# Building the first half of the one-hot selection matrix one visit ahead in the edge aggregation phases

A Trainium2 kernel in raw Bass, reviewed for correctness before it was run.

## The reference

~~~python
import numpy as np
import jax
import jax.numpy as jnp
def _softmax(x, axis=-1):
    return jax.nn.softmax(x, axis=axis)
def _gelu(x):
    return jax.nn.gelu(x, approximate=True)
def _silu(x):
    return jax.nn.silu(x)
def _sigmoid(x):
    return jax.nn.sigmoid(x)
def _layernorm(x, axis=-1, eps=1e-05):
    m = jnp.mean(x, axis=axis, keepdims=True)
    v = jnp.var(x, axis=axis, keepdims=True)
    return (x - m) / jnp.sqrt(v + eps)
def _scatter_add(tgt, idx, src, axis=0):
    return tgt.at[idx].add(src)
def _segment_sum(src, seg, n):
    return jax.ops.segment_sum(src, seg, n)
kernel_name = 'mk_gnn_resnorm_d2_gnn_r8_a71037'
def setup_inputs(seed: int=0):
    np.random.seed(seed)
    _w = jnp.asarray
    def _rec_inputs():
        import jax
        import jax.numpy as jnp
        _gk = jax.random.key(seed)
        x = -0.000202 + 1 * jax.random.normal(jax.random.fold_in(_gk, 1), (12500, 64), jnp.float32)
        src = jax.random.randint(jax.random.fold_in(_gk, 2), (400000,), 0, 12500, jnp.int32)
        dst = jnp.minimum((12500 * jax.random.uniform(jax.random.fold_in(_gk, 3), (400000,)) ** 2.0).astype(jnp.int32), 99999)
        _o = jnp.argsort(dst, stable=True)
        src = src[_o]
        dst = dst[_o]
        edge_attr_64 = -0.000129727 + 1.00004 * jax.random.normal(jax.random.fold_in(_gk, 12), (400000, 64), jnp.float32)
        return (x, src, dst, edge_attr_64)
    x, src, dst, edge_attr_64 = _rec_inputs()
    def _L0_gnn_setup():
        import jax, jax.numpy as jnp
        import numpy as np
        N_NODES = 12500
        def mean_aggregate(x, src, dst, num_nodes):
            msgs = x[src]
            summed = jax.ops.segment_sum(msgs, dst, num_segments=num_nodes)
            deg = jax.ops.segment_sum(jnp.ones((src.shape[0],), x.dtype), dst, num_segments=num_nodes)
            deg = jnp.maximum(deg, 1.0)
            return summed / deg[:, None]
        key = jax.random.key(seed)
        ks = jax.random.split(key, 8)
        F, H, C = (64, 16, 64)
        E = 125000
        x = jax.random.normal(ks[0], (N_NODES, F), dtype=jnp.float32)
        edge_index = jax.random.randint(ks[1], (2, E), 0, N_NODES, dtype=jnp.int64)
        s = 1.0 / np.sqrt(F)
        sh = 1.0 / np.sqrt(H)
        return {'x': x, 'edge_index': edge_index, 'W_lin': jax.random.normal(ks[2], (F, C), jnp.float32) * s, 'b_lin': jnp.zeros((C,), jnp.float32), 'W1_agg': jax.random.normal(ks[3], (C, H), jnp.float32) * s, 'W1_root': jax.random.normal(ks[4], (C, H), jnp.float32) * s, 'b1': jnp.zeros((H,), jnp.float32), 'W2_agg': jax.random.normal(ks[5], (H, C), jnp.float32) * sh, 'W2_root': jax.random.normal(ks[6], (H, C), jnp.float32) * sh, 'b2': jnp.zeros((C,), jnp.float32)}
    _L0_gnn_all = _L0_gnn_setup()
    _L0_gnn_in = {k: v for k, v in _L0_gnn_all.items() if k in ('W_lin', 'b_lin', 'W1_agg', 'W1_root', 'b1', 'W2_agg', 'W2_root', 'b2')}
    del _L0_gnn_all
    def _L1_gnn_setup():
        import jax, jax.numpy as jnp
        import numpy as np
        LOG2 = float(np.log(2.0))
        def ssp(x):
            return jax.nn.softplus(x) - LOG2
        V, E, F, EIN, H = (6250, 100000, 64, 64, 64)
        key = jax.random.key(seed)
        ks = jax.random.split(key, 16)
        def lin(k, out_d, in_d):
            bound = 1.0 / np.sqrt(in_d)
            k1, k2 = jax.random.split(k)
            W = jax.random.uniform(k1, (out_d, in_d), jnp.float32, -bound, bound)
            b = jax.random.uniform(k2, (out_d,), jnp.float32, -bound, bound)
            return (W, b)
        Wn, bn = lin(ks[0], H, F)
        We1, be1 = lin(ks[1], H, EIN)
        We2, be2 = lin(ks[2], H, H)
        Wc, bc = lin(ks[3], F, H)
        Wp, bp = lin(ks[4], F, F)
        return {'node_feats_in': jax.random.normal(ks[5], (V, F), jnp.float32), 'edge_feats': jax.random.normal(ks[6], (E, EIN), jnp.float32), 'src': jax.random.randint(ks[7], (E,), 0, V, jnp.int32), 'dst': jax.random.randint(ks[8], (E,), 0, V, jnp.int32), 'Wn': Wn, 'bn': bn, 'We1': We1, 'be1': be1, 'We2': We2, 'be2': be2, 'Wc': Wc, 'bc': bc, 'Wp': Wp, 'bp': bp}
    _L1_gnn_all = _L1_gnn_setup()
    _L1_gnn_in = {k: v for k, v in _L1_gnn_all.items() if k in ('Wn', 'bn', 'We1', 'be1', 'We2', 'be2', 'Wc', 'bc', 'Wp', 'bp')}
    del _L1_gnn_all
    return {'x': x, 'src': src, 'dst': dst, 'edge_attr_64': edge_attr_64, 'L0_gnn_W_lin': _L0_gnn_in['W_lin'], 'L0_gnn_b_lin': _L0_gnn_in['b_lin'], 'L0_gnn_W1_agg': _L0_gnn_in['W1_agg'], 'L0_gnn_W1_root': _L0_gnn_in['W1_root'], 'L0_gnn_b1': _L0_gnn_in['b1'], 'L0_gnn_W2_agg': _L0_gnn_in['W2_agg'], 'L0_gnn_W2_root': _L0_gnn_in['W2_root'], 'L0_gnn_b2': _L0_gnn_in['b2'], 'L1_gnn_Wn': _L1_gnn_in['Wn'], 'L1_gnn_bn': _L1_gnn_in['bn'], 'L1_gnn_We1': _L1_gnn_in['We1'], 'L1_gnn_be1': _L1_gnn_in['be1'], 'L1_gnn_We2': _L1_gnn_in['We2'], 'L1_gnn_be2': _L1_gnn_in['be2'], 'L1_gnn_Wc': _L1_gnn_in['Wc'], 'L1_gnn_bc': _L1_gnn_in['bc'], 'L1_gnn_Wp': _L1_gnn_in['Wp'], 'L1_gnn_bp': _L1_gnn_in['bp']}
def reference(x, src, dst, edge_attr_64, L0_gnn_W_lin, L0_gnn_b_lin, L0_gnn_W1_agg, L0_gnn_W1_root, L0_gnn_b1, L0_gnn_W2_agg, L0_gnn_W2_root, L0_gnn_b2, L1_gnn_Wn, L1_gnn_bn, L1_gnn_We1, L1_gnn_be1, L1_gnn_We2, L1_gnn_be2, L1_gnn_Wc, L1_gnn_bc, L1_gnn_Wp, L1_gnn_bp):
    import jax
    import jax.numpy as jnp
    def _L0_gnn_ref(x, edge_index, W_lin, b_lin, W1_agg, W1_root, b1, W2_agg, W2_root, b2):
        import jax, jax.numpy as jnp
        import numpy as np
        N_NODES = 12500
        def mean_aggregate(x, src, dst, num_nodes):
            msgs = x[src]
            summed = jax.ops.segment_sum(msgs, dst, num_segments=num_nodes)
            deg = jax.ops.segment_sum(jnp.ones((src.shape[0],), x.dtype), dst, num_segments=num_nodes)
            deg = jnp.maximum(deg, 1.0)
            return summed / deg[:, None]
        src, dst = (edge_index[0], edge_index[1])
        h = x @ W_lin + b_lin
        agg1 = mean_aggregate(h, src, dst, N_NODES)
        h = jnp.tanh(agg1 @ W1_agg + h @ W1_root + b1)
        agg2 = mean_aggregate(h, src, dst, N_NODES)
        out = jnp.tanh(agg2 @ W2_agg + h @ W2_root + b2)
        return out
    def _L1_gnn_ref(node_feats_in, edge_feats, src, dst, Wn, bn, We1, be1, We2, be2, Wc, bc, Wp, bp):
        import jax, jax.numpy as jnp
        import numpy as np
        LOG2 = float(np.log(2.0))
        def ssp(x):
            return jax.nn.softplus(x) - LOG2
        V = node_feats_in.shape[0]
        h = node_feats_in @ Wn.T + bn
        h_src = h[src]
        w = ssp(edge_feats @ We1.T + be1)
        w = ssp(w @ We2.T + be2)
        m = h_src * w
        agg = jax.ops.segment_sum(m, dst, num_segments=V)
        out = ssp(agg @ Wc.T + bc)
        return out @ Wp.T + bp
    edge_index = jnp.stack([src, dst])
    x = _layernorm(x + _L0_gnn_ref(x, edge_index, L0_gnn_W_lin, L0_gnn_b_lin, L0_gnn_W1_agg, L0_gnn_W1_root, L0_gnn_b1, L0_gnn_W2_agg, L0_gnn_W2_root, L0_gnn_b2), axis=-1)
    x = _layernorm(x + _L1_gnn_ref(x, edge_attr_64, src, dst, L1_gnn_Wn, L1_gnn_bn, L1_gnn_We1, L1_gnn_be1, L1_gnn_We2, L1_gnn_be2, L1_gnn_Wc, L1_gnn_bc, L1_gnn_Wp, L1_gnn_bp), axis=-1)
    return x
_drawn_inputs = setup_inputs
def setup_inputs(seed=0):
    import zlib
    import numpy as np
    out = dict(_drawn_inputs(seed))
    spreads = {'L0_gnn_b_lin': (0.0, 0.1), 'L0_gnn_b1': (0.0, 0.1), 'L0_gnn_b2': (0.0, 0.1)}
    factors = {'L1_gnn_be1': 5.555, 'L1_gnn_bc': 2.736}
    for name, (base, spread) in spreads.items():
        noise = np.random.default_rng([zlib.crc32(name.encode()), seed]).standard_normal(out[name].shape)
        drawn = base * np.exp(spread * noise) if base else spread * noise
        out[name] = jnp.asarray(drawn.astype(out[name].dtype))
    for name, factor in factors.items():
        out[name] = (out[name] * factor).astype(out[name].dtype)
    return out
~~~

## The kernel before

This version passed the check below.

Parts that the change does not touch are left out, as marked.

~~~python
import concourse.bass as bass
import concourse.mybir as mybir
from contextlib import ExitStack
F32 = mybir.dt.float32
I32 = mybir.dt.int32
ALU = mybir.AluOpType
ACT = mybir.ActivationFunctionType
AX = mybir.AxisListType
P = 128
V = 12500
E = 400000
F = 64
H = 16
LOG2 = 0.6931471805599453
EPS = 1e-5
SLOTS = 25
EB = P * SLOTS
NB = E // EB
PAIRS = (SLOTS + 1) // 2
HALVES = ((0, 13), (13, SLOTS))
GROUPS = ((0, 4), (4, 7), (7, 10), (10, 13))
NG = len(GROUPS)
WIN = 128
NW = -(-V // WIN)
VP = NW * WIN
SUB = 125
NSUB = 4
CH = SUB * NSUB
NC = V // CH
assert NB * EB == E and NC * CH == V
MSG0 = 48
ONES_AT = 32
def gnn_kernel(nc, x, src, dst, edge, W_lin, b_lin, W1_agg, W1_root, b1, W2_agg, W2_root, b2,
               WnT, bn, We1T, be1, We2T, be2, WcT, bc, WpT, bp, out):
    ctx = ExitStack()
    with ctx:
        def sb(name, shape, dt=F32):
            return ctx.enter_context(nc.sbuf_tensor(name, shape, dt))
        def pb(name, shape):
            return ctx.enter_context(nc.psum_tensor(name, shape, F32))
        def sem(name):
            return ctx.enter_context(nc.semaphore(name))
        p1_table = nc.dram_tensor("p1_table", (V, H), F32).ap()
        h1_table = nc.dram_tensor("h1_table", (V, H), F32).ap()
        hn_table = nc.dram_tensor("hn_table", (V, F), F32).ap()
        deg_dram = nc.dram_tensor("deg_dram", (2, VP), F32).ap()
        src_v = src.rearrange("(n p j) -> n p j", p=P, j=SLOTS)
        dst_v = dst.rearrange("(n p j) -> p n j", p=P, j=SLOTS)
        edge_v = edge.rearrange("(n p j) f -> n p (j f)", p=P, j=SLOTS)
        def chunks(t):
            return t.rearrange("(c s q) f -> c q s f", s=NSUB, q=SUB)
        out_v = chunks(out)
        x_all = x.rearrange("(t q) f -> q t f", q=SUB)
        X_PARTS = 5
        X_TILES = NC * NSUB // X_PARTS
        p1_v, h1_v, hn_v = chunks(p1_table), chunks(h1_table), chunks(hn_table)
        ident = sb("ident", [P, P])
        iota_i = sb("iota_i", [P, P], I32)
        iota_row = sb("iota_row", [P, WIN])
        win_base_i = sb("win_base_i", [P, NW], I32)
        win_base = sb("win_base", [P, NW])
        upto = sb("upto", [P, P])
        zeros = sb("zeros", [F, CH])
        ones_row = sb("ones_row", [1, P])
        ones_blk = sb("ones_blk", [F, P])
        w_lin = sb("w_lin", [F, F])
        w1a = sb("w1a", [F, H])
        w1r = sb("w1r", [F, H])
        w2a = sb("w2a", [H, F])
        w2r = sb("w2r", [H, F])
        wn = sb("wn", [F, F])
        wc = sb("wc", [F, 2 * F])
        wp = sb("wp", [F, F])
        we2 = sb("we2", [F, F])
        we1_2 = sb("we1_2", [P, P])
        we2_2 = sb("we2_2", [P, P])
        c_lin = sb("c_lin", [F, 1])
        c_b1 = sb("c_b1", [H, 1])
        c_be1 = sb("c_be1", [P, 1])
        n_be1 = sb("n_be1", [P, 1])
        c_bc = sb("c_bc", [F, 1])
        n_bc = sb("n_bc", [F, 1])
        bc_off = sb("bc_off", [F, 1])
        be1_off = sb("be1_off", [F, 1])
        be1_wide = sb("be1_wide", [F, P])
        r_b2 = sb("r_b2", [1, F])
        r_bn = sb("r_bn", [1, F])
        r_be2 = sb("r_be2", [1, F])
        r_bp = sb("r_bp", [1, F])
        be2_wide = sb("be2_wide", [P, 8 * F])
        dst_f = sb("dst_f", [P, NB, SLOTS])
        dst_ext = sb("dst_ext", [P, 2, NB])
        ext_t = sb("ext_t", [NB, 2])
        ext_i = sb("ext_i", [NB, 2], I32)
        win_lo = sb("win_lo", [NB, 1])
        win_hi = sb("win_hi", [NB, 1])
        win_n = sb("win_n", [NB, 1])
        win_row = sb("win_row", [1, NB])
        visits = sb("visits", [1, 3 * NB], I32)
        src_i = [sb(f"src_i{u}", [P, SLOTS], I32) for u in range(2)]
        hot = [sb(f"hot{h}", [P, b - a, WIN]) for h, (a, b) in enumerate(HALVES)]
        big = sb("big", [P, 2, SLOTS * F])
        rows = [big[:, u, :].rearrange("p (j f) -> p j f", f=F) for u in range(2)]
        msgs = [big[:, u, 0:SLOTS * MSG0].rearrange("p (j f) -> p j f", f=MSG0) for u in range(2)]
        acc = sb("acc", [F, VP])
        shared = sb("shared", [P, V])
        hT = shared[0:H, :]
        XE = (SLOTS + 1) * F
        x_e = [shared[:, u * XE:(u + 1) * XE] for u in range(2)]
        xT_e, lg1, s1, gate_e, lg2 = (shared[:, k * XE:(k + 1) * XE] for k in range(2, 7))
        x1 = sb("x1", [SUB, NC * NSUB, F])
        x_n = [sb(f"x_n{b}", [SUB, NSUB, F]) for b in range(2)]
        nT = [sb(f"nT{b}", [F, CH]) for b in range(2)]
        nT2 = [sb(f"nT2_{b}", [F, CH]) for b in range(2)]
        h_chunk = [sb(f"h_chunk{b}", [H, CH]) for b in range(2)]
        inv_deg = sb("inv_deg", [H, CH])
        deg_wide = sb("deg_wide", [P, NW])
        o_small = [sb(f"o_small{b}", [SUB, NSUB, H]) for b in range(2)]
        o_wide = [sb(f"o_wide{b}", [SUB, NSUB, F]) for b in range(2)]
# ... lines 120 to 130 left out
        dst_in = sem("dst_in")
        iotas = sem("iotas")
        consts = sem("consts")
        small = sem("small")
# ... lines 135 to 156 left out
        ALL_IN = 16 * (len(loads) + len(corners))
        def chunks_of(eng, *stages):
            lags = [lag for _, lag in stages]
            since = 2 * -(-(max(lags) + 2) // 2)
            to = NC - NC % 2
            def step(t, g=None):
                for stage, lag in stages:
                    if g is None and not 0 <= t - lag < NC:
                        continue
                    if g is None:
                        stage(t - lag, (t - lag) // 2, (t - lag) % 2)
                    else:
                        stage(2 * g + (t - lag), g + (t - lag) // 2, (t - lag) % 2)
            for t in range(since):
                step(t)
            with eng.Fori(since // 2, to // 2) as g:
                for b in range(2):
                    step(b, g)
            for t in range(to, NC + max(lags)):
                step(t)
        def later(c):
            return not isinstance(c, int) or c >= 2
        def wait_chunk(eng, signal, c):
            eng.wait_ge(signal, c + 1)
        def wait_freed(eng, signal, c):
            if later(c):
                eng.wait_ge(signal, c - 1)
        def wait_stored(eng, stores, c, g, b):
            if later(c):
                eng.wait_ge(stores[b], 16 * g)
        def all_stored(eng, stores):
            eng.wait_ge(stores[0], 16 * (NC - NC // 2))
            eng.wait_ge(stores[1], 16 * (NC // 2))
        def features(ps):
            return ps[0:SUB, 0:NSUB * F].rearrange("q (s f) -> q s f", f=F)
        with nc.Block() as block:
            @block.sync
            def _(sp):
                for k in range(X_PARTS):
                    sp.dma_start(x1[:, k * X_TILES:(k + 1) * X_TILES, :],
                                 x_all[:, k * X_TILES:(k + 1) * X_TILES, :]).then_inc(a_x_in, 16)
                    if k == 0:
                        sp.dma_start(dst_f[:, :, :].bitcast(I32), dst_v).then_inc(dst_in, 16)
                def store_p1(c, g, b):
                    wait_chunk(sp, a_out, c)
                    sp.dma_start(p1_v[c], o_small[b][:, :, :]).then_inc(a_store[b], 16)
                chunks_of(sp, (store_p1, 0))
                all_stored(sp, a_store)
            @block.gpsimd
            def _(pool):
                pool.memset(ident[:, :], 0.0)
                pool.memset(upto[:, :], 1.0)
                pool.memset(zeros[:, :], 0.0)
                pool.memset(ones_row[:, :], 1.0)
                pool.memset(ones_blk[:, :], 1.0)
                pool.memset(we1_2[:, :], 0.0)
                pool.memset(we2_2[:, :], 0.0)
                pool.iota(iota_i[:, :], pattern=[[1, WIN]], base=0, channel_multiplier=0)
                pool.iota(win_base_i[:, :], pattern=[[WIN, NW]], base=0, channel_multiplier=0).then_inc(iotas, 1)
                pool.wait_ge(iotas, 1)
                pool.affine_select(out=ident[:, :], in_=ident[:, :], compare_op=ALU.not_equal, fill=1.0,
                                   base=0, pattern=[[-1, P]], channel_multiplier=1)
                pool.affine_select(out=upto[:, :], in_=upto[:, :], compare_op=ALU.is_ge, fill=0.0,
                                   base=0, pattern=[[1, P]], channel_multiplier=-1)
                pool.memset(acc[:, :], 0.0)
                pool.memset(big[:, :, :], 1.0).then_inc(consts, 1)
                def x_chunk(c, g, b):
                    wait_freed(pool, a_xT_psum, c)
                    if later(c):
                        pool.sem_inc(waited, 1)
                    pool.tensor_copy(x_n[b][:, :, :], x1[:, bass.ds(c * NSUB, NSUB), :]).then_inc(a_x_chunk, 1)
                pool.wait_ge(a_x_in, 16 * X_PARTS)
                chunks_of(pool, (x_chunk, 0))
            @block.scalar
            def _(act):
                for tile, dram in loads:
                    act.dma_start(tile, dram).then_inc(weights_in, 16)
                act.wait_ge(iotas, 1)
                for tile, dram in corners:
                    act.dma_start(tile, dram).then_inc(weights_in, 16)
                act.wait_ge(weights_in, ALL_IN)
                def x_turned(c, g, b):
                    wait_chunk(act, a_xT_psum, c)
                    act.copy(nT[b][:, :], bank[b][0:F, 0:CH]).then_inc(a_xT, 1)
                def h0(c, g, b):
                    wait_chunk(act, a_h_psum, c)
                    wait_freed(act, a_p_psum, c)
                    act.activation(nT2[b][:, :], bank[2 + b][0:F, 0:CH], ACT.Identity,
                                   bias=c_lin[:, :]).then_inc(a_h, 1)
                chunks_of(act, (x_turned, 0), (h0, 1))
            @block.tensor
            def _(pe):
                pe.wait_ge(consts, 1)
                pe.wait_ge(weights_in, ALL_IN)
                def turn_x(c, g, b):
                    wait_chunk(pe, a_x_chunk, c)
                    pe.sem_inc(waited, 1)
                    for s in range(NSUB):
                        last = pe.transpose(bank[b][0:F, s * SUB:(s + 1) * SUB], x_n[b][:, s, :],
                                            ident[0:SUB, 0:SUB])
                    last.then_inc(a_xT_psum, 1)
                def h0(c, g, b):
                    wait_chunk(pe, a_xT, c)
                    pe.sem_inc(waited, 1)
                    pe.matmul(bank[2 + b][0:F, 0:CH], w_lin[:, :], nT[b][:, :], start=True,
                              stop=True).then_inc(a_h_psum, 1)
                def products(c, g, b):
                    wait_chunk(pe, a_h, c)
                    wait_freed(pe, a_out, c)
                    pe.sem_inc(waited, 1)
                    for s in range(NSUB):
                        pe.matmul(bank[4 + b][0:SUB, s * H:(s + 1) * H], nT2[b][:, s * SUB:(s + 1) * SUB],
                                  w1a[:, :], start=True, stop=True)
                    pe.matmul(bank[6 + b][0:H, 0:CH], w1r[:, :], nT2[b][:, :], start=True,
                              stop=True).then_inc(a_p_psum, 1)
                chunks_of(pe, (turn_x, 0), (h0, 1), (products, 2))
                pe.wait_ge(a_out, NC)
# ... lines 274 to 286 left out
            def _(dve):
                dve.wait_ge(iotas, 1)
                dve.tensor_copy(iota_row[:, :], iota_i[:, :])
                dve.tensor_copy(win_base[:, :], win_base_i[:, :])
                dve.wait_ge(weights_in, ALL_IN)
                dve.wait_ge(consts, 1)
# ... lines 293 to 298 left out
                dve.wait_ge(dst_in, 16)
                dve.tensor_copy(dst_f[:, :, :], dst_f[:, :, :].bitcast(I32))
                dve.drain()
                dve.tensor_reduce(dst_ext[:, 0, :], dst_f[:, :, :], AX.X, ALU.min)
                dve.tensor_reduce(dst_ext[:, 1, :], dst_f[:, :, :], AX.X, ALU.max).then_inc(small, 1)
                def out_p1(c, g, b):
                    wait_chunk(dve, a_p_psum, c)
                    wait_stored(dve, a_store, c, g, b)
                    dve.tensor_scalar(hT[:, bass.ds(c * CH, CH)], bank[6 + b][0:H, 0:CH], c_b1[:, :], None, ALU.add)
                    dve.tensor_copy(o_small[b][:, :, :],
                                    bank[4 + b][0:SUB, 0:NSUB * H].rearrange("q (s f) -> q s f", f=H)).then_inc(a_out, 1)
# ... lines 310 to 315 left out
                dve.drain()
                dve.tensor_single_scalar(ext_i[:, :], ext_i[:, :], WIN.bit_length() - 1, ALU.arith_shift_right)
                dve.drain()
                dve.tensor_copy(win_lo[:, :], ext_i[:, 0:1])
                dve.tensor_copy(win_hi[:, :], ext_i[:, 1:2])
                dve.drain()
                dve.scalar_tensor_tensor(win_n[:, :], win_hi[:, :], 1.0, win_lo[:, :], ALU.add,
                                         ALU.subtract).then_inc(ext_sb, 1)
                dve.wait_ge(visit_psum, 1)
                dve.tensor_copy(win_row[:, :], bank[5][0:1, NB:2 * NB])
                dve.tensor_copy(visits[:, NB:2 * NB], bank[5][0:1, 0:NB])
                dve.tensor_copy(visits[:, 2 * NB:3 * NB], bank[5][0:1, 2 * NB:3 * NB])
                dve.drain()
                dve.tensor_tensor(visits[:, 0:NB], bank[5][0:1, 0:NB], win_row[:, :], ALU.subtract)
                dve.wait_ge(be2_psum, 1)
                for k in range(8):
                    dve.tensor_copy(be2_wide[:, k * F:(k + 1) * F], bank[6][:, 0:F])
        def windows(eng, n, with_first):
            since = eng.value_load(visits[0:1, bass.ds(n, 1)], min_val=0, max_val=NB * NW - 1)
            to = eng.value_load(visits[0:1, bass.ds(n + NB, 1)], min_val=1, max_val=NB * NW)
            if not with_first:
                return since, to, None
            first = eng.value_load(visits[0:1, bass.ds(n + 2 * NB, 1)], min_val=0, max_val=NW - 1)
            return since, to, first
        def edge_phase(tag, table, buf, width, cols, with_edges):
            idx_in = [sem(f"{tag}_idx_in{u}") for u in range(2)]
            gathered = [sem(f"{tag}_gathered{u}") for u in range(2)]
            block_used = sem(f"{tag}_block_used")
            hot_made = [sem(f"{tag}_hot_made{h}") for h in range(2)]
            hot_used = [sem(f"{tag}_hot_used{h}") for h in range(2)]
            acc_added = sem(f"{tag}_acc_added")
            sums = bank[7]
# ... lines 348 to 368 left out
            with nc.Block() as block:
# ... lines 370 to 386 left out
                    body(NB - 2, NB // 2 - 1, 1, last=True)
                    body(NB - 1, NB // 2, 0, last=True)
                @block.gpsimd
                def _(pool):
                    def body(n, g, u):
                        pool.wait_ge(block_used, n + 1)
                        pool.wait_ge(idx_in[u], 16 * (g + 1))
                        pool.sem_inc(waited, 1)
                        for j in range(SLOTS):
                            pool.indirect_dma_start(
                                buf[u][:, j, 0:width], None, table,
                                bass.IndirectOffsetOnAxis(ap=src_i[u][:, j:j + 1], axis=0),
                            ).then_inc(gathered[u], 16)
                    blocks(pool, body)
                @block.tensor
                def _(pe):
                    pe.sem_inc(block_used, 2)
                    if with_edges:
                        pe.sem_inc(e_used, 2)
                    pe.sem_inc(hot_used[0], 1)
                    pe.sem_inc(hot_used[1], 1)
                    def transposes(n, g, u, q):
                        if q == 0:
                            pe.wait_ge(e_in[u], 16 * (g + 1))
                        a, b = GROUPS[q]
                        for k in range(a, b):
                            last = pe.transpose(pX[q % 2][:, (k - a) * P:(k - a + 1) * P],
                                                x_e[u][:, k * P:(k + 1) * P], ident[:, :])
                        last.then_inc(xT_psum, 1)
                        if q == NG - 1:
                            pe.wait_ge(xT_psum, NG * n + NG)
                            pe.sem_inc(e_used, 1)
                    def first_layer(n, g, u):
                        transposes(n, g, u, 0)
                        for q in range(NG):
                            if q + 1 < NG:
                                transposes(n, g, u, q + 1)
                            cs, w = cols_of(q)
                            pe.wait_ge(xT_made, NG * n + q + 1)
                            pe.wait_ge(u_made, NG * n + q + 1)
                            pe.matmul(pZ[q][:, 0:w], we1_2[:, :], xT_e[:, cs], start=True,
                                      stop=True).then_inc(z1_psum, 1)
                    def second_layer(n):
                        for q, (a, b) in enumerate(GROUPS):
                            pe.wait_ge(s1_made, NG * n + q + 1)
                            for k in range(a, b):
                                last = pe.matmul(pZ[q][:, (k - a) * P:(k - a + 1) * P], s1[:, k * P:(k + 1) * P],
                                                 we2_2[:, :], start=True, stop=True)
                            last.then_inc(z2_psum, 1)
                    def add_up(n, g, u):
                        if with_edges:
                            pe.wait_ge(gated, n + 1)
                        else:
                            pe.wait_ge(gathered[u], 16 * SLOTS * (g + 1))
                        since, to, _ = windows(pe, n, False)
                        with pe.Fori(since, to) as visit:
                            pe.wait_ge(acc_added, visit + 1)
                            for h, (a, b) in enumerate(HALVES):
                                pe.wait_ge(hot_made[h], visit + 1)
                                for j in range(a, b):
                                    last = pe.matmul(sums[0:cols, 0:WIN], buf[u][:, j, 0:cols],
                                                     hot[h][:, j - a, :], start=(j == 0), stop=(j == SLOTS - 1))
                                last.then_inc(hot_used[h], 1)
                        pe.drain().then_inc(block_used, 1)
                    def body(n, g, u, last=False):
                        if with_edges:
                            second_layer(n + 1)
                            if not last:
                                first_layer(n + 2, g + 1, u)
                        add_up(n, g, u)
                    if with_edges:
                        first_layer(0, 0, 0)
                        second_layer(0)
                        first_layer(1, 0, 1)
                    with pe.Fori(0, NB // 2 - 1) as g:
                        for u in range(2):
                            body(2 * g + u, g, u)
                    body(NB - 3, NB // 2 - 1, 0)
                    body(NB - 2, NB // 2 - 1, 1, last=True)
                    add_up(NB - 1, NB // 2, 0)
                if with_edges:
                    @block.scalar
                    def _(act):
                        act.preload_act_table_set("natural_log_exp_and_others")
                        def log_of(o, in_, bias, made):
                            if bias is None:
                                act.activation(o, in_, ACT.Abs)
                            else:
                                act.activation(o, in_, ACT.Abs, bias=bias)
                            act.drain()
                            act.activation(o, o, ACT.Exp, scale=-1.0)
                            act.drain()
                            act.activation(o, o, ACT.Ln, bias=1.0).then_inc(made, 1)
                        def copies(n):
                            for q in range(NG):
                                cs, w = cols_of(q)
                                act.wait_ge(xT_psum, NG * n + q + 1)
                                act.copy(xT_e[:, cs], pX[q % 2][:, 0:w]).then_inc(xT_made, 1)
                        def first_logs(n):
                            for q in range(NG):
                                cs, w = cols_of(q)
                                act.wait_ge(z1_psum, NG * n + q + 1)
                                log_of(lg1[:, cs], pZ[q][:, 0:w], c_be1[:, :], log1_made)
                        def second_logs(n):
                            for q in range(NG):
                                cs, w = cols_of(q)
                                act.wait_ge(u_made, NG * n + q + NG + 1)
                                log_of(lg2[:, cs], gate_e[:, cs], None, log2_made)
                        copies(0)
                        first_logs(0)
                        with act.Fori(0, NB - 1) as n:
                            copies(n + 1)
                            second_logs(n)
                            first_logs(n + 1)
                        second_logs(NB - 1)
                @block.vector
                def _(dve):
                    dve.sem_inc(acc_added, 1)
                    if with_edges:
                        dve.sem_inc(u_made, NG)
                    def first_activation(n):
                        for q in range(NG):
                            cs, w = cols_of(q)
                            dve.wait_ge(log1_made, NG * n + q + 1)
                            dve.scalar_tensor_tensor(s1[:, cs], pZ[q][:, 0:w], n_be1[:, :], lg1[:, cs],
                                                     ALU.max, ALU.add).then_inc(s1_made, 1)
                    def second_values(n):
                        for q in range(NG):
                            cs, w = cols_of(q)
                            dve.wait_ge(z2_psum, NG * n + q + 1)
                            dve.tensor_tensor(gate_e[:, cs], pZ[q][:, 0:w], be2_wide[:, 0:w],
                                              ALU.add).then_inc(u_made, 1)
                    def gates(n):
                        for q in range(NG):
                            cs, w = cols_of(q)
                            dve.wait_ge(log2_made, NG * n + q + 1)
                            dve.scalar_tensor_tensor(gate_e[:, cs], gate_e[:, cs], 0.0, lg2[:, cs],
                                                     ALU.max, ALU.add)
                    def add_up(n, g, u, values_ahead=True):
                        since, to, first = windows(dve, n, True)
                        if with_edges:
                            dve.wait_ge(gathered[u], 16 * SLOTS * (g + 1))
                            dve.sem_inc(waited, 1)
                            dve.drain()
                            h = big[:, u, :]
                            dve.scalar_tensor_tensor(h, gate_e[:, 0:SLOTS * F], -LOG2, h, ALU.add,
                                                     ALU.mult).then_inc(gated, 1)
                            if values_ahead:
                                dve.wait_ge(gated, n + 1)
                                second_values(n + 1)
                        with dve.Fori(since, to) as visit:
                            window = nc.s_assert_within(
                                visit - since + first, 0, NW - 1,
                                skip_runtime_bounds_check_because="a visit's window is that of a dst")
                            for h, (a, b) in enumerate(HALVES):
                                dve.wait_ge(hot_used[h], visit + 1)
                                d = dst_f[:, bass.ds(n, 1), a:b].rearrange("p o j -> p (o j)")
                                dve.scalar_tensor_tensor(
                                    hot[h][:, :, :], d.unsqueeze(2).to_broadcast([P, b - a, WIN]),
                                    win_base[:, bass.ds(window, 1)],
                                    iota_row[:, :].unsqueeze(1).to_broadcast([P, b - a, WIN]),
                                    ALU.subtract, ALU.is_equal).then_inc(hot_made[h], 1)
                            dve.wait_ge(hot_used[1], visit + 2)
                            dve.wait_ge(acc_added, visit + 1)
                            a_w = acc[0:cols, bass.ds(window * WIN, WIN)]
                            dve.tensor_tensor(a_w, a_w, sums[0:cols, 0:WIN], ALU.add).then_inc(acc_added, 1)
                    def body(n, g, u, last=False):
                        add_up(n, g, u)
                        if with_edges:
                            gates(n + 1)
                            if not last:
                                first_activation(n + 2)
                    if with_edges:
                        first_activation(0)
                        second_values(0)
                        gates(0)
                        first_activation(1)
                    with dve.Fori(0, NB // 2 - 1) as g:
                        for u in range(2):
                            body(2 * g + u, g, u)
                    body(NB - 3, NB // 2 - 1, 0)
                    body(NB - 2, NB // 2 - 1, 1, last=True)
                    add_up(NB - 1, NB // 2, 0, values_ahead=False)
        def wide(per_row):
            return per_row.unsqueeze(2).to_broadcast([SUB, NSUB, F])
        def norm_center(dve, y, var, var_made):
            dve.drain()
            dve.tensor_reduce(st_sum[:, :], y, AX.X, ALU.add)
            dve.drain()
            dve.tensor_scalar(st_mean[:, :], st_sum[:, :], 1.0 / F, None, ALU.mult)
            dve.drain()
            dve.tensor_tensor(y, y, wide(st_mean[:, :]), ALU.subtract)
            dve.drain()
            dve.tensor_tensor(sq[:, :, :], y, y, ALU.mult)
            dve.drain()
            dve.tensor_reduce(st_sum[:, :], sq[:, :, :], AX.X, ALU.add)
            dve.drain()
            dve.tensor_scalar(var, st_sum[:, :], 1.0 / F, EPS, ALU.mult, ALU.add).then_inc(var_made, 1)
        def inverse_root(act, o, var, made):
            act.activation(o, var, ACT.Ln)
            act.drain()
            act.activation(o, o, ACT.Exp, scale=-0.5).then_inc(made, 1)
        edge_phase("e1", p1_table, msgs, H, MSG0, False)
        b_pre = sem("b_pre")
        b_h = sem("b_h")
        b_h_psum = sem("b_h_psum")
        b_out = sem("b_out")
        b_store = [sem(f"b_store{b}") for b in range(2)]
        b_deg_out = sem("b_deg_out")
        b_deg_in = sem("b_deg_in")
        b_inv = sem("b_inv")
        b_inv_out = sem("b_inv_out")
        b_inv_in = sem("b_inv_in")
        with nc.Block() as block:
            @block.vector
            def _(dve):
                dve.wait_ge(b_deg_in, 16)
                dve.tensor_scalar(deg_wide[:, :], deg_wide[:, :], 1.0, None, ALU.max)
                dve.drain()
                dve.reciprocal(deg_wide[:, :], deg_wide[:, :]).then_inc(b_inv, 1)
                dve.wait_ge(b_inv_in, 16)
                def mean_and_root(c, g, b):
                    cs = bass.ds(c * CH, CH)
                    wait_freed(dve, b_h, c)
                    dve.sem_inc(waited, 1)
# ... lines 612 to 617 left out
                def out_h1(c, g, b):
                    wait_chunk(dve, b_h_psum, c)
                    wait_stored(dve, b_store, c, g, b)
                    dve.sem_inc(waited, 1)
                    dve.tensor_copy(hT[:, bass.ds(c * CH, CH)], nT[b][0:H, :])
                    dve.tensor_copy(o_small[b][:, :, :],
                                    bank[b][0:SUB, 0:NSUB * H].rearrange("q (s f) -> q s f", f=H)).then_inc(b_out, 1)
# ... lines 625 to 644 left out
            def _(sp):
# ... lines 646 to 650 left out
                sp.wait_ge(b_inv_out, 16)
                sp.dma_start(acc[ONES_AT:ONES_AT + H, :], deg_dram[1:2, :].to_broadcast([H, VP])).then_inc(b_inv_in, 16)
                def store_h1(c, g, b):
                    wait_chunk(sp, b_out, c)
# ... lines 655 to 658 left out
            def _(pool):
                with pool.Fori(0, NC) as c:
                    wait_chunk(pool, b_pre, c)
                    pool.sem_inc(waited, 1)
                    pool.tensor_copy(acc[0:H, bass.ds(c * CH, CH)], zeros[0:H, :])
        edge_phase("e2", h1_table, msgs, H, H, False)
        c_mean = sem("c_mean")
# ... lines 666 to 669 left out
        with nc.Block() as block:
            @block.vector
            def _(dve):
                def mean(c, g, b):
                    cs = bass.ds(c * CH, CH)
                    wait_freed(dve, c_o_psum, c)
                    dve.sem_inc(waited, 1)
# ... lines 677 to 680 left out
                def residual(c, g, b):
                    wait_chunk(dve, c_tanh, c)
                    y = x1[:, bass.ds(c * NSUB, NSUB), :]
                    dve.tensor_tensor(y, yv[b][:, :, :], y, ALU.add)
                    norm_center(dve, y, x1_var[:, bass.ds(c * NSUB, NSUB)], c_var)
                chunks_of(dve, (mean, 0), (residual, 1))
            @block.gpsimd
            def _(pool):
                def copies(c, g, b):
                    wait_freed(pool, c_o_psum, c)
                    pool.sem_inc(waited, 1)
                    pool.tensor_copy(h_chunk[b][:, :], hT[:, bass.ds(c * CH, CH)]).then_inc(c_root, 1)
                    wait_chunk(pool, c_mean, c)
                    pool.sem_inc(waited, 1)
                    pool.tensor_copy(acc[:, bass.ds(c * CH, CH)], zeros[:, :])
                chunks_of(pool, (copies, 0))
            @block.scalar
# ... lines 698 to 724 left out
        with nc.Block() as block:
# ... lines 726 to 737 left out
            def _(dve):
                dve.wait_ge(f_rstd, 1)
                def divide(c, g, b):
                    y = x1[:, bass.ds(c * NSUB, NSUB), :]
                    dve.tensor_tensor(y, y, wide(x1_rstd[:, bass.ds(c * NSUB, NSUB)]), ALU.mult)
                    wait_freed(dve, f_xT_psum, c)
                    if later(c):
# ... lines 745 to 789 left out
        with nc.Block() as block:
            @block.tensor
            def _(pe):
                def first(c, g, b):
                    wait_freed(pe, d_s, c)
                    pe.matmul(bank[b][:, 0:CH], wc[:, :], acc[:, bass.ds(c * CH, CH)], start=True,
                              stop=True).then_inc(d_c_psum, 1)
                def second(c, g, b):
# ... lines 798 to 804 left out
                    last.then_inc(d_o_psum, 1)
                chunks_of(pe, (first, 0), (second, 1))
            @block.scalar
            def _(act):
# ... lines 809 to 823 left out
            def _(dve):
# ... lines 825 to 831 left out
                def residual(c, g, b):
                    wait_chunk(dve, d_o_psum, c)
                    dve.tensor_tensor(yv[b][:, :, :], features(bank[2 + b]), x1[:, bass.ds(c * NSUB, NSUB), :],
                                      ALU.add).then_inc(d_y, 1)
                    norm_center(dve, yv[b][:, :, :], st_var[b][:, :], d_var)
# ... lines 837 to 849 left out
_INS = ["x", "src", "dst", "edge", "W_lin", "b_lin", "W1_agg", "W1_root", "b1", "W2_agg", "W2_root", "b2",
        "WnT", "bn", "We1T", "be1", "We2T", "be2", "WcT", "bc", "WpT", "bp"]
def kernel(x, src, dst, edge_attr_64, L0_gnn_W_lin, L0_gnn_b_lin, L0_gnn_W1_agg, L0_gnn_W1_root, L0_gnn_b1,
# ... lines 853 to 869 left out
    for name, value in zip(_INS, values):
        a = np.ascontiguousarray(value)
        arrays[f"in_{name}"] = a
        args.append(nc.dram_tensor(f"in_{name}", a.shape, mybir.dt.from_np(a.dtype), kind="ExternalInput").ap())
    args.append(nc.dram_tensor("out_dram", (V, F), F32, kind="ExternalOutput").ap())
# ... lines 875 to 878 left out
~~~

## The change

The segment-sum loop alternates between the Vector engine, which builds one-hot matrices, and the Tensor engine, which multiplies messages by them. The change prepares `hot[0]` for the first window before the loop and for window `window + 1` inside each trip, so the Tensor engine can start its next visit as soon as the Vector engine has added the previous sums into `acc`. Each block therefore makes one `hot[0]` more than it uses. The Tensor engine's wait on `hot_made[0]` grows by `n` to skip those extras, and `win_base` gains a column so that the window after the last is addressable.

~~~diff
--- before.py
+++ after.py
@@ -56,10 +56,10 @@
         p1_v, h1_v, hn_v = chunks(p1_table), chunks(h1_table), chunks(hn_table)
         ident = sb("ident", [P, P])
         iota_i = sb("iota_i", [P, P], I32)
         iota_row = sb("iota_row", [P, WIN])
-        win_base_i = sb("win_base_i", [P, NW], I32)
-        win_base = sb("win_base", [P, NW])
+        win_base_i = sb("win_base_i", [P, NW + 1], I32)
+        win_base = sb("win_base", [P, NW + 1])
         upto = sb("upto", [P, P])
         zeros = sb("zeros", [F, CH])
         ones_row = sb("ones_row", [1, P])
         ones_blk = sb("ones_blk", [F, P])
@@ -211,9 +211,9 @@
                 pool.memset(ones_blk[:, :], 1.0)
                 pool.memset(we1_2[:, :], 0.0)
                 pool.memset(we2_2[:, :], 0.0)
                 pool.iota(iota_i[:, :], pattern=[[1, WIN]], base=0, channel_multiplier=0)
-                pool.iota(win_base_i[:, :], pattern=[[WIN, NW]], base=0, channel_multiplier=0).then_inc(iotas, 1)
+                pool.iota(win_base_i[:, :], pattern=[[WIN, NW + 1]], base=0, channel_multiplier=0).then_inc(iotas, 1)
                 pool.wait_ge(iotas, 1)
                 pool.affine_select(out=ident[:, :], in_=ident[:, :], compare_op=ALU.not_equal, fill=1.0,
                                    base=0, pattern=[[-1, P]], channel_multiplier=1)
                 pool.affine_select(out=upto[:, :], in_=upto[:, :], compare_op=ALU.is_ge, fill=0.0,
@@ -441,9 +441,9 @@
                         since, to, _ = windows(pe, n, False)
                         with pe.Fori(since, to) as visit:
                             pe.wait_ge(acc_added, visit + 1)
                             for h, (a, b) in enumerate(HALVES):
-                                pe.wait_ge(hot_made[h], visit + 1)
+                                pe.wait_ge(hot_made[h], visit + 1 + (n if h == 0 else 0))
                                 for j in range(a, b):
                                     last = pe.matmul(sums[0:cols, 0:WIN], buf[u][:, j, 0:cols],
                                                      hot[h][:, j - a, :], start=(j == 0), stop=(j == SLOTS - 1))
                                 last.then_inc(hot_used[h], 1)
@@ -521,8 +521,17 @@
                             cs, w = cols_of(q)
                             dve.wait_ge(log2_made, NG * n + q + 1)
                             dve.scalar_tensor_tensor(gate_e[:, cs], gate_e[:, cs], 0.0, lg2[:, cs],
                                                      ALU.max, ALU.add)
+                    def make_hot(h, n, window, used):
+                        dve.wait_ge(hot_used[h], used)
+                        a, b = HALVES[h]
+                        d = dst_f[:, bass.ds(n, 1), a:b].rearrange("p o j -> p (o j)")
+                        dve.scalar_tensor_tensor(
+                            hot[h][:, :, :], d.unsqueeze(2).to_broadcast([P, b - a, WIN]),
+                            win_base[:, bass.ds(window, 1)],
+                            iota_row[:, :].unsqueeze(1).to_broadcast([P, b - a, WIN]),
+                            ALU.subtract, ALU.is_equal).then_inc(hot_made[h], 1)
                     def add_up(n, g, u, values_ahead=True):
                         since, to, first = windows(dve, n, True)
                         if with_edges:
                             dve.wait_ge(gathered[u], 16 * SLOTS * (g + 1))
@@ -533,20 +542,15 @@
                                                      ALU.mult).then_inc(gated, 1)
                             if values_ahead:
                                 dve.wait_ge(gated, n + 1)
                                 second_values(n + 1)
+                        make_hot(0, n, first, since + 1)
                         with dve.Fori(since, to) as visit:
                             window = nc.s_assert_within(
                                 visit - since + first, 0, NW - 1,
                                 skip_runtime_bounds_check_because="a visit's window is that of a dst")
-                            for h, (a, b) in enumerate(HALVES):
-                                dve.wait_ge(hot_used[h], visit + 1)
-                                d = dst_f[:, bass.ds(n, 1), a:b].rearrange("p o j -> p (o j)")
-                                dve.scalar_tensor_tensor(
-                                    hot[h][:, :, :], d.unsqueeze(2).to_broadcast([P, b - a, WIN]),
-                                    win_base[:, bass.ds(window, 1)],
-                                    iota_row[:, :].unsqueeze(1).to_broadcast([P, b - a, WIN]),
-                                    ALU.subtract, ALU.is_equal).then_inc(hot_made[h], 1)
+                            make_hot(1, n, window, visit + 1)
+                            make_hot(0, n, window + 1, visit + 2)
                             dve.wait_ge(hot_used[1], visit + 2)
                             dve.wait_ge(acc_added, visit + 1)
                             a_w = acc[0:cols, bass.ds(window * WIN, WIN)]
                             dve.tensor_tensor(a_w, a_w, sums[0:cols, 0:WIN], ALU.add).then_inc(acc_added, 1)
~~~

## The check

The check is the build for the chip, then a run in the instruction-level simulator with its race detector on. The run must end, and the outputs must be finite and agree with the reference within bounds. The ways it can end:

A. it passes
B. a data race: two accesses to the same memory (SBUF, PSUM or DRAM) that nothing orders, a PSUM bank conflict among them
C. a semaphore race: a wait that different increments can meet, or an increment or clear that is not ordered with a wait and can change what the wait sees
D. deadlock or hang: instructions wait on each other for ever, whether the build finds the cycle, the simulator stops, or the run times out
E. NaN or inf turns up in an output or on the way
F. wrong values: finite, but they differ from the reference by more than the check allows
G. a read of memory that was never written or still holds another tile's data, or an access out of bounds
H. the build refuses the kernel: no space, an operand or instruction that the hardware rules do not allow, or a check of the builder such as low-precision accumulation
I. the chip stops the program with an error

## The review, before the run

**Count of `hot_made[0]`.** A block with visits `since..to-1` now makes `hot[0]` T + 1 times, where T = to - since. Before block n the count is since + n. The pre-loop call raises it to since + n + 1, which is the first wait `visit + 1 + n`. Trip `visit` raises it to visit + n + 2, which is the next visit's wait. After the last trip it stands at to + n + 1, while block n + 1 first waits for to + n + 2. The Tensor engine therefore cannot consume the speculative matrix. `hot_made[1]` keeps one increment per visit.

**Count of `hot_used[0]`.** The initial `pe.sem_inc(hot_used[0], 1)` plus one per visit gives visit + 2 after half 0 of `visit`. `make_hot(0, n, window + 1, visit + 2)` therefore overwrites only after the Tensor engine has read. The pre-loop wait `since + 1` is met once the previous block's matmuls are done.

**Deadlock.** The in-loop wait for half 0 of `visit` needs `hot_made[0]`, already given, and `acc_added >= visit + 1`, given by the previous add. Half 1 needs only `make_hot(1, n, window, visit + 1)`, issued before the wait. In the edge phase, `second_values(n + 1)` still precedes the new pre-loop call, so `first_layer(n + 2)` gets its `u_made`. No cycle found.

**Semaphore sources.** Only the Vector engine raises `hot_made`. After the setup increment only matmuls raise `hot_used`. The waits are monotone.

**Bounds and initialisation.** `window + 1` reaches NW = 98. `win_base` now has 99 columns, filled by the widened iota and copied whole. The largest value, 12544, is exact in fp32. The extra 8 bytes per partition are negligible.

**PSUM.** `sums` is still read after `hot_used[1] >= visit + 2` and rewritten after `acc_added`. This is unchanged.

**Values.** The next trip's window is exactly `window + 1` with the same `n`, and the extra matrix is never multiplied. The arithmetic is unchanged.

**Least trusted: two consecutive Vector writes of `hot[0]` across a block boundary.** In the last trip of block n, visit = to - 1, the Vector engine writes the speculative `hot[0]`. Block n + 1 then writes the same bytes in `make_hot(0, n, first, since + 1)`. Its only wait is `hot_used[0] >= to + 1`. That same threshold, visit + 2 = to + 1, already released the speculative write, so it says nothing about that write having finished.

Between the two writes stand the waits on `hot_used[1]` and on an earlier `acc_added`, the add into `acc`, and register loads. None of them observes the speculative write's completion. The Tensor engine does not wait for that increment before the rewrite either. In the old loop every rewrite was ordered through the Tensor engine's consumption of the previous matrix. The unused matrix has no consumer, so that chain is gone.

With edges, the `dve.drain()` and the `gated` wait at the next block's start happen to order the pair. Phases `e1` and `e2` pass `with_edges=False` and skip both, so the gap appears from block 0 to block 1 of `e1`.

The remaining question is whether the detector accepts program order for two writes of one engine. The kernel elsewhere does not rely on it for Vector writes. `dve.wait_ge(gated, n + 1)` before `second_values` is a Vector wait on the engine's own increment, needed only for a write after a read of `gate_e`. Visible same-engine reuses go through a drain, a self-wait or another engine. The Trainium skill's VectorE page shows that adjacent Vector instructions are not fully fenced, though its measured failure is a read after a write. In-order Vector writes would probably give correct bytes, so a detector that exempts them would pass this version.

A missing self-wait such as `hot_made[0] >= since + n`, or a drain before the pre-loop call, would close the gap.

Chances: A 0.40, B 0.51, C 0.02, D 0.02, E 0.00, F 0.02, G 0.01, H 0.02, I 0.00.

Forecast: B.

## The result

The version failed with a data race.

~~~text
RaceCondition: Single-core race (core 0)
WRITE(hot0) without proper synchronization with prior op WRITE(hot0) which is DVE instruction #82, but this WRITE is only synchronized with DVE instructions through #81.
Prior Instruction I-1198 : DVE TensorScalarPtr out=[dt.float32@hot0_set:[[1664, 128], [1, 1664]]] in=[dt.float32@dst_f_set:R[DVE_tmp_1166][[3125, 128], [1, 13], [0, 128]], dt.float32@win_base_set:R[DVE_tmp_1203][[99, 128], [1, 1]], dt.float32@iota_row_set:[[128, 128], [0, 13], [1, 128]]] op0=AluOpType.subtract reverse0=False op1=AluOpType.is_equal reverse1=False apply_transpose=False is_tensor_scalar_addr=False is_scalar_tensor_tensor=True is_tensor_tensor_scan=False negate_second_output=False  update:S[e1_hot_made0]++1
Current Instruction I-1264 : DVE TensorScalarPtr out=[dt.float32@hot0_set:[[1664, 128], [1, 1664]]] in=[dt.float32@dst_f_set:R[DVE_tmp_1269][[3125, 128], [1, 13], [0, 128]], dt.float32@win_base_set:R[DVE_tmp_1273][[99, 128], [1, 1]], dt.float32@iota_row_set:[[128, 128], [0, 13], [1, 128]]] op0=AluOpType.subtract reverse0=False op1=AluOpType.is_equal reverse1=False apply_transpose=False is_tensor_scalar_addr=False is_scalar_tensor_tensor=True is_tensor_tensor_scan=False negate_second_output=False  update:S[e1_hot_made0]++1
~~~

## The repair

A later version passed the same check. Against the failing version:

~~~diff
--- before.py
+++ after.py
@@ -537,18 +537,19 @@
                             dve.wait_ge(gathered[u], 16 * SLOTS * (g + 1))
                             dve.sem_inc(waited, 1)
                             dve.drain()
                             h = big[:, u, :]
                             dve.scalar_tensor_tensor(h, gate_e[:, 0:SLOTS * F], -LOG2, h, ALU.add,
                                                      ALU.mult).then_inc(gated, 1)
                             if values_ahead:
                                 dve.wait_ge(gated, n + 1)
                                 second_values(n + 1)
+                        dve.drain()
                         make_hot(0, n, first, since + 1)
                         with dve.Fori(since, to) as visit:
                             window = nc.s_assert_within(
                                 visit - since + first, 0, NW - 1,
                                 skip_runtime_bounds_check_because="a visit's window is that of a dst")
                             make_hot(1, n, window, visit + 1)
                             make_hot(0, n, window + 1, visit + 2)
                             dve.wait_ge(hot_used[1], visit + 2)
                             dve.wait_ge(acc_added, visit + 1)
~~~

## Why

**The fault.** The change makes `hot[0]` one visit ahead. Each block now issues `make_hot(0, n, window + 1, visit + 2)` in its last trip for a visit that does not exist. No matmul ever reads that matrix. The next write of the same bytes is the new call before the next block's loop, `make_hot(0, n, first, since + 1)`.

**The numbers.** Let block n run visits `since` to `to - 1`. `visits` holds running totals, so the next block's `since` equals this block's `to`.

- The last trip has visit = to - 1. Its speculative write waits for `hot_used[0]` to reach visit + 2 = to + 1.
- The next block's pre-loop write waits for `hot_used[0]` to reach since + 1 = to + 1.

The second wait repeats a threshold that was met before the first write was issued, so it says nothing about that write having finished.

**What stands between the two writes.** With `with_edges` false there are three things: `dve.wait_ge(hot_used[1], visit + 2)`, `dve.wait_ge(acc_added, visit + 1)` with the add into `acc`, and the register loads of `windows`.

The `hot_used[1]` wait goes through the Tensor engine and covers the preceding `make_hot(1, n, window, visit + 1)`. The `acc_added` wait concerns an earlier add. Neither covers the speculative write, whose own increment of `hot_made[0]` nobody waits for before the rewrite.

**How this gives the message.** The report says that the second write is synchronized through DVE instruction #81 but not #82. That fits `make_hot(1, …)` as #81, ordered through `hot_used[1]`, and the speculative write as #82 right after it.

The two reported instructions have different ids and both update `e1_hot_made0`. By the code, every other pair of successive `hot[0]` writes within one phase is ordered by the Tensor engine's use of the earlier matrix. The pair must therefore be an in-loop write and the next block's pre-loop write. The message does not print block or trip numbers.

**The repair.** The single added line, `dve.drain()` before `make_hot(0, n, first, since + 1)`, makes the Vector engine finish everything earlier, including the speculative write, before the rewrite is issued. This is a real ordering: the Trainium skill's PSUM page says that a drain waits for the engine to go fully idle. It cures the missing order and does not hide it from the detector. The rest of the printed repair is unchanged context.

In the edge phase the older `dve.drain()` ahead of the gating multiply already lay between the two writes, so there the new line is redundant for this pair. The drain also comes before the first `hot[0]` write of each phase.

**Not part of the fault.** The offset `visit + 1 + (n if h == 0 else 0)` and the extra `win_base` column survive into the passing version unchanged.

A narrower cure would be `dve.wait_ge(hot_made[0], since + n)` in place of the drain, since exactly since + n increments precede block n (not run). At n = 0 of a phase that wait is for zero, so it orders nothing there.

**Not settled.** No run isolates the edge phase of the failing version, and the message reports one race. The cost of one drain per block is not shown.

## On a chip

Nothing shown establishes harm on a chip: both writes come from the same in-order engine over the same bytes, and the Tensor engine's count for `hot_made[0]` includes both increments. The skill's VectorE page measures stale data only for a read after a write with no semaphore between, and says one intervening Vector instruction removes it; here the add into `acc` intervenes. A write after a write is not measured there, so safety is likely but unproven.

## The review in hindsight

The review was right in letter and place. The deciding step was comparing two thresholds: the pre-loop wait `hot_used[0] >= to + 1` is the one that "already released the speculative write". It then saw that "The unused matrix has no consumer, so that chain is gone."

It also listed what lies between the two writes and saw that `with_edges=False` skips the drain, which puts the failure in `e1`, as the message shows. The drain it proposed before the pre-loop call is the repair that passed.

Its margin over a pass was small, 0.51 against 0.40, because it could not settle whether the detector accepts program order for two writes of one engine. The run settles that for these two Vector writes: it does not.

One small gap is that `hot` is shared by all the phases and the review did not look at the last speculative write of a phase. Nothing shown says that this pair raced.

## What to carry to other kernels

When a producer is moved one step ahead, look at the step made for nothing at the end of each loop: its buffer has no reader, so the chain through the consumer that ordered the next overwrite is gone. Compare the threshold of the next write's wait with the one that released the unused write; if they are equal, the wait orders nothing between them. Here the race detector did not accept the Vector engine's program order for two writes to the same bytes, so put a drain or a wait on the write's own semaphore between them. Matching semaphore counts show that the consumer skips the extra item, not that the buffer is safe to write again.
